# Causal attention, latent attention and a mixture of experts with normalised residuals

A Trainium2 kernel in raw Bass, and a series of changes to it. Each change is traced through the code, then its result is given.

The kernel runs as a series of blocks, each giving the engines in it their own instruction streams, and orders them by counted semaphores. The first blocks load and transpose the inputs and run causal attention over 32 head pairs: the tensor engine projects and scores, the scalar engine applies Tanh and Exp, GPSIMD masks and the vector engine splits operands into high and low parts. A middle block adds, normalises and makes latent queries, keys and values; the next runs latent attention in 16 groups with paired buffers `q_rows`, `k_rows`, `v_cols` and `ow_rows`, and projects through PSUM bank `BX` into `acc`. The last blocks route tokens to eight experts, run Gelu on `HP` banks, accumulate in `hs`, normalise and store the result.

## The inputs

The reference program's inputs, by name, type and shape:

~~~text
L0_attn_states: float32 [4, 1024, 128]
L0_attn_Wq: float32 [128, 1024]
L0_attn_bq: float32 [1024]
L0_attn_Wk: float32 [128, 1024]
L0_attn_bk: float32 [1024]
L0_attn_Wv: float32 [128, 1024]
L0_attn_bv: float32 [1024]
L0_attn_Wo: float32 [1024, 128]
L0_attn_bo: float32 [128]
L0_ffn_q_w: float32 [128, 128]
L0_ffn_q_b: float32 [128]
L0_ffn_k_w: float32 [128, 64]
L0_ffn_k_b: float32 [64]
L0_ffn_v_w: float32 [128, 64]
L0_ffn_v_b: float32 [64]
L0_ffn_o_w: float32 [128, 128]
L0_ffn_o_b: float32 [128]
L0_ffn_router_w: float32 [128, 8]
L0_ffn_router_b: float32 [8]
L0_ffn_w1: float32 [8, 128, 256]
L0_ffn_b1: float32 [8, 256]
L0_ffn_w2: float32 [8, 256, 128]
L0_ffn_b2: float32 [8, 128]
~~~

## The kernel

This version passes the check below. Parts that the changes do not touch are left out, as marked.

~~~python
from contextlib import ExitStack
import concourse.bass as bass
from concourse import mybir
F32 = mybir.dt.float32
F16 = mybir.dt.float16
BF16 = mybir.dt.bfloat16
U32 = mybir.dt.uint32
ALU = mybir.AluOpType
ACT = mybir.ActivationFunctionType
AX = mybir.AxisListType
P = 128
B, S, D = 4, 1024, 128
T = S // P
NT = B * T
HALF = 512
H1, DH = 16, 64
PAIRS = H1 // 2
N1 = B * PAIRS
WSCALE = 64.0
H2, KD = 16, 4
LAT = H2 * KD
GH = 4
GROUPS = H2 // GH
N2 = B * GROUPS
PARTS = 3
PROD = PARTS * PARTS * KD
MAXROW = 64
E, F = 8, 256
FC = F // P
EPS = 1e-5
CAUSAL = [
# ... lines 32 to 37 left out
WIDTH = [1024, 1024, 1024, 1024, 512]
QSLOT, KSLOT, VSLOT, NSLOT = 0, 4, 8, 11
class Steps:
    def __init__(self, eng, sem, per=0, turn=0):
        self.eng, self.sem, self.n, self.turn = eng, sem, 0, turn
        self.base = turn * per
    def done(self, ins):
        self.n += 1
        ins.then_inc(self.sem, 1)
        return self.n
    def now(self, n=None):
        self.eng.wait_ge(self.sem, self.base + (self.n if n is None else n))
def upto(eng, sem, count):
    if not isinstance(count, int) or count > 0:
        eng.wait_ge(sem, count)
def build(nc, states, Wq, bq, Wk, bk, Wv, bv, Wo, bo, q_w, q_b, k_w, k_b, v_w, v_b, o_w, o_b,
          router_w, router_b, w1, b1, w2, b2, out):
    x_dram = states.rearrange("b (t p) d -> p (b t) d", p=P)
    out_dram = out.rearrange("b (t p) d -> p (b t) d", p=P)
    parts_dram = nc.dram_tensor("latent_parts", (B, PARTS, 2 * LAT, S), BF16, kind="Internal").ap()
    with ExitStack() as ctx:
        def sb(name, shape, dt=F32):
            return ctx.enter_context(nc.sbuf_tensor(name, shape, dt))
        def sem(name):
            return ctx.enter_context(nc.semaphore(name))
        apart = sem("apart")
        def wait_apart(eng, semaphore, count):
            if not isinstance(count, int) or count > 0:
                eng.wait_ge(semaphore, count)
                eng.sem_inc(apart, 1)
        psum = ctx.enter_context(nc.psum_tensor("psum", [P, 8 * HALF], F32))
        def bank(n, count=1):
            return psum[:, n * HALF:(n + count) * HALF]
        X = sb("X", [P, NT, D])
        acc = sb("acc", [P, NT, D])
        hs = sb("hs", [P, NT, D])
        ident = sb("ident", [P, P])
        identb = sb("identb", [P, P], BF16)
        stats = sb("stats", [P, NT, 6])
# ... lines 77 to 125 left out
        with nc.Block() as block:
            @block.sync
            def _(sp):
                for b in range(B):
                    sp.dma_start(X[:, b * T:(b + 1) * T, :], x_dram[:, b * T:(b + 1) * T, :]).then_inc(x_in[b], 16)
                HD = D // H2
                for dst, src in ((w_lat[:, 0:LAT], q_w.rearrange("d (h r) -> d h r", r=HD)[:, :, 0:KD]),
                                 (w_lat[:, LAT:], k_w), (w_lv[:, :], v_w), (w_router[:, :], router_w),
                                 (b_lat[LAT:, :], k_b.rearrange("(n a) -> n a", a=1)), (b2_sb[0:E, :], b2),
                                 (b1_in[0:E * FC, :], b1.rearrange("e (c f) -> (e c) f", c=FC))):
                    sp.dma_start(dst, src).then_inc(small_in, 16)
                for h in range(H2):
                    sp.dma_start(b_lat[h * KD:(h + 1) * KD, :], q_b[h * HD:h * HD + KD].rearrange("(n a) -> n a", a=1)
                                 ).then_inc(small_in, 16)
            @block.scalar
            def _(act):
# ... lines 142 to 150 left out
                for dst, src in ((bo_b, bo), (vb_b, v_b), (ob_b, o_b), (rb_b, router_b)):
                    act.dma_start(dst[:, :], src.partition_broadcast(P)).then_inc(small_in, 16)
                act.wait_ge(w_got, 48)
                for t, slot in ((0, QSLOT), (1, KSLOT)):
# ... lines 155 to 160 left out
                                     ACT.Copy, scale=WSCALE).then_inc(whi_done, 1)
                act.wait_ge(b_got, 96)
                nc.scalar.activation(vb_hi[0:64, :], vbias[0:64, :], ACT.Copy, scale=WSCALE).then_inc(whi_done, 1)
                for b in range(B):
                    act.wait_ge(xt_ps, b + 1)
                    nc.scalar.copy(xT_all[:, b, 0, :], bank(2 * b, 2)).then_inc(xt_hi, 1)
                act.wait_ge(biasT_ps, 1)
                act.wait_ge(xt_lo, 1)
                nc.scalar.copy(qk_bias, bank(0)[:, 0:2 * H1].rearrange("p (t h) -> p t h", t=2)).then_inc(a0s, 1)
                nc.scalar.copy(b1T[:, :], bank(0)[:, 2 * H1:2 * H1 + E * FC]).then_inc(a0s, 1)
                act.wait_ge(small_in, 16 * (4 + 7 + H2))
                act.wait_ge(a0s, 2)
            @block.gpsimd
            def _(pool):
                nc.gpsimd.memset(ident[:, :], 0.0).then_inc(consts0, 1)
                pool.wait_ge(consts0, 1)
                nc.gpsimd.affine_select(out=ident[:, :], in_=ident[:, :], compare_op=ALU.not_equal, fill=1.0,
                                        base=0, pattern=[[-1, P]], channel_multiplier=1).then_inc(consts, 1)
                nc.gpsimd.memset(vbias, 0.0).then_inc(consts, 1)
                nc.gpsimd.memset(bias_in, 0.0).then_inc(consts, 1)
                nc.gpsimd.memset(mhalf[:, :], -0.5).then_inc(consts, 1)
                nc.gpsimd.memset(ones, 1.0).then_inc(consts, 1)
                pool.wait_ge(consts, 1)
                nc.gpsimd.tensor_copy(identb[:, :], ident[:, :]).then_inc(consts, 1)
                nc.gpsimd.memset(acc[:, :, :], 0.0).then_inc(consts, 1)
                pool.wait_ge(consts, 7)
                for b in range(B):
                    now = slice(b * T, (b + 1) * T)
                    pool.wait_ge(mv0, b + 1)
                    nc.gpsimd.tensor_scalar(rstd[:, now], mv[:, now, 1], EPS, None, ALU.add).then_inc(p0, 1)
                    pool.wait_ge(p0, b + 1)
                    nc.gpsimd.tensor_tensor(rstd[:, now], rstd[:, now], mhalf[:, now], ALU.pow).then_inc(rstd0, 1)
            @block.vector
            def _(dve):
# ... lines 195 to 235 left out
            def _(pe):
                pe.wait_ge(consts, 1)
                for b in range(B):
                    pe.wait_ge(xn0, b + 1)
                    for t in range(T):
                        last = nc.tensor.transpose(bank(2 * b, 2)[:, t * P:(t + 1) * P], hs[:, b * T + t, :], ident[:, :])
                    last.then_inc(xt_ps, 1)
                pe.wait_ge(b_got, 96)
                pe.wait_ge(xt_lo, 1)
                for t in range(2):
                    last = nc.tensor.transpose(bank(0)[:, t * H1:(t + 1) * H1], bias_in[0:H1, t, :], ident[0:H1, 0:H1])
                pe.wait_ge(small_in, 16 * (4 + 7 + H2))
                last = nc.tensor.transpose(bank(0)[:, 2 * H1:2 * H1 + E * FC], b1_in[0:E * FC, :],
                                           ident[0:E * FC, 0:E * FC])
                last.then_inc(biasT_ps, 1)
# ... lines 251 to 268 left out
        SC = [bank(0, 2), bank(2, 2)]
        PJ = bank(4, 2)
        OUT = [bank(6), bank(7)]
# ... lines 272 to 280 left out
        with nc.Block() as block:
# ... lines 282 to 308 left out
            def _(pe):
                def project(n, j, slot):
                    for half in range(2):
                        o = slot[:, half * HALF:(half + 1) * HALF]
                        at = 4 * (j % 2) + 2 * (j // 2)
                        passes = ((0, 0), (0, 1), (1, 0))
                        for m, (w, x) in enumerate(passes):
                            last = nc.tensor.matmul(o, w_qk[:, at + w, :], xT[:, x, half * HALF:(half + 1) * HALF],
                                                    start=(m == 0), stop=(m == 2))
                    last.then_inc(proj_done, 1)
# ... lines 319 to 360 left out
                def pair(i, first=False, last=False):
                    n = i + 1
                    pe.wait_ge(split_done, 4 * i + 2)
                    scores(0, 0)
                    values(i)
                    pe.wait_ge(split_done, 4 * i + 4)
                    upto(pe, den_read, i)
                    scores(1, 0)
                    for s in range(2):
                        pe.wait_ge(exp_done, 10 * i + 1 + s)
                        scores(s, 1)
                    pe.wait_ge(vals_ready, i + 1)
# ... lines 373 to 376 left out
                    for s in range(2):
                        pe.wait_ge(exp_done, 10 * i + 3 + s)
                        scores(s, 2)
                    context(1)
                    for s in range(2):
                        pe.wait_ge(exp_done, 10 * i + 5 + s)
                        scores(s, 3)
                    context(2)
                    for s in range(2):
                        pe.wait_ge(exp_done, 10 * i + 7 + s)
                        scores(s, 4)
                    if not last:
# ... lines 389 to 395 left out
                    if not last:
                        pe.wait_ge(exp_done, 10 * i + 9)
                        project(n, 1, SC[0])
                    pe.wait_ge(masked, 6 * i + 6)
# ... lines 400 to 403 left out
                    pe.wait_ge(sums_done, i + 1)
                    pe.wait_ge(exp_done, 10 * i + 10)
                    denominators()
                    if not last:
# ... lines 408 to 415 left out
                pe.wait_ge(tanh_done, 3)
                project(0, 3, PJ)
                pair(0, first=True)
                with pe.Fori(1, N1 - 1) as i:
                    pair(i)
                pair(N1 - 1, last=True)
                pe.wait_ge(acc_added, N1 - 1)
                output(N1 - 1)
            @block.scalar
            def _(act):
                def tanh(n, j, slot):
                    act.wait_ge(proj_done, 4 * n + j + 1)
                    wait_apart(act, split_done, 4 * n + j - 1)
                    head = (n % PAIRS) * 2 + j // 2
                    nc.scalar.activation(qk_f32[j % 2], slot, ACT.Tanh, scale=1.0 / WSCALE,
                                         bias=qk_bias[:, j % 2, bass.ds(head, 1)]).then_inc(tanh_done, 1)
                def exp(i, s, g):
                    act.wait_ge(scores_done, 10 * i + 2 * g + s + 1)
                    nc.scalar.activation(probs[s][g], SC[s][:, 0:WIDTH[g]], ACT.Exp,
                                         scale=DH ** -0.5).then_inc(exp_done, 1)
                def pair(i, last=False):
                    upto(act, pv_done, 5 * i)
                    upto(act, sums_done, i)
                    upto(act, den_done, i)
                    exp(i, 0, 0)
                    act.wait_ge(vproj_done, i + 1)
# ... lines 442 to 453 left out
                with act.Fori(1, N1 - 1) as i:
                    pair(i)
                pair(N1 - 1, last=True)
            @block.gpsimd
            def _(pool):
                def keep_causal(v, blocks):
                    return nc.gpsimd.affine_select(out=v, in_=v, compare_op=ALU.is_ge, fill=0.0, base=0,
                                                   pattern=([[0, blocks]] if blocks > 1 else []) + [[1, P]], channel_multiplier=-1)
                def mask(i, s, g):
                    wait_apart(pool, exp_done, 10 * i + 2 * g + s + 1)
                    if g == 4:
                        last = keep_causal(probs[s][g].rearrange("p (a c) -> p a c", a=2)[:, :, 0:P], 2)
                    else:
                        keep_causal(probs[s][g].rearrange("p (a c) -> p a c", a=2)[:, :, 0:P], 2)
                        last = keep_causal(probs[s][g][:, 7 * P:], 1)
                    last.then_inc(masked, 1)
                def pair(i):
                    for s in range(2):
                        mask(i, s, 0)
                    upto(pool, sums_done, i)
                    for s in range(2):
                        pool.wait_ge(exp_done, 10 * i + 5 + s)
                        nc.gpsimd.tensor_tensor(sum_full[s], probs[s][1], probs[s][2], ALU.add).then_inc(full_summed, 1)
                    for g in (3, 4):
                        for s in range(2):
                            mask(i, s, g)
                pair(0)
                with pool.Fori(1, N1) as i:
                    pair(i)
            @block.vector
            def _(dve):
                def split(n, j, steps):
                    s, src = j // 2, qk_f32[j % 2]
                    dve.wait_ge(tanh_done, 4 * n + j + 1)
                    if j % 2 == 0:
                        steps.done(nc.vector.tensor_copy(q_hi[s], src))
                        steps.now()
                        nc.vector.tensor_tensor(q_lo[s], src, q_hi[s], ALU.subtract).then_inc(split_done, 1)
                    else:
                        steps.done(nc.vector.tensor_copy(k_hl[s], src))
                        steps.now()
                        nc.vector.tensor_tensor(k_hl[s][DH:, :], src[DH:, :], k_hl[s][DH:, :],
                                                ALU.subtract).then_inc(split_done, 1)
                def add_output(i):
                    dve.wait_ge(wo_done, i + 1)
# ... lines 499 to 600 left out
        aoT = a3.take(HALF)
        def tiles(v, b, count=T, first=0):
            return v[:, bass.ds(b * T + first, count), :]
        def wide(row, count=T):
            return row.unsqueeze(1).to_broadcast([P, count, row.shape[-1]])
        with nc.Block() as block:
            @block.vector
            def _(dve):
                nc.vector.tensor_tensor(head_rows, ident[:, MAXROW:MAXROW + GH], ident[:, MAXROW + GH:MAXROW + 2 * GH],
                                        ALU.add).then_inc(init3h, 1)
                dve.wait_ge(init3h, 1)
                nc.vector.tensor_tensor(head_rows, head_rows, ident[:, MAXROW + 2 * GH:MAXROW + 3 * GH],
                                        ALU.add).then_inc(init3h, 1)
                with dve.Fori(0, B) as b:
                    steps = Steps(dve, d2, D2, b)
                    def moments(src, turn):
                        for t in range(T):
                            steps.done(nc.vector.bn_stats(stats[:, turn * T + t, :], src[:, t, :]))
                        steps.now()
                        for t in range(T):
                            last = nc.vector.bn_aggr(mv[:, turn * T + t, :], stats[:, turn * T + t, :])
                        last.then_inc(stats2, 1)
                    def normed(dst, src, turn):
                        dve.wait_ge(rstd2, 2 * b + turn + 1)
                        for t in range(T):
                            at = turn * T + t
                            last = nc.vector.tensor_scalar(dst[:, t, :], src[:, t, :], mv[:, at, 0:1],
                                                           rstd[:, at:at + 1], ALU.subtract, ALU.mult)
                        return last
                    a, x = tiles(acc, b), tiles(X, b)
                    nc.vector.tensor_tensor(a, a, wide(bo_b[:, :]), ALU.add).then_inc(attn_sum2, 1)
                    wait_apart(dve, tanh2, b + 1)
                    moments(a, 0)
                    steps.done(normed(a, a, 0))
                    steps.now()
                    steps.done(nc.vector.tensor_tensor(x, x, a, ALU.add))
                    steps.now()
                    moments(x, 1)
                    normed(hs_b, x, 1).then_inc(hs_ready, 1)
                    dve.wait_ge(lv_ps, b + 1)
                    nc.vector.tensor_tensor(tiles(lat_vals, b), bank(4).rearrange("p (t c) -> p t c", t=T),
                                            wide(vb_b[:, :]), ALU.add).then_inc(lv_ready, 1)
                    dve.wait_ge(qk_ready, 2 * b + 2)
                    nc.vector.tensor_tensor(qk_rest, qk, qk_part[0], ALU.subtract).then_inc(rest_ready, 1)
                    dve.wait_ge(part1_ready, b + 1)
                    nc.vector.tensor_tensor(qk_part[2], qk_rest, qk_part[1], ALU.subtract).then_inc(part2_ready, 1)
                    dve.wait_ge(hs_kept, b + 1)
                    for c in range(PARTS):
                        dve.wait_ge(parts_out[c], 16 * (b + 1))
                    assert steps.n == D2, steps.n
            @block.gpsimd
            def _(pool):
                for v in (q_rows[0], q_rows[1], k_rows[0], k_rows[1]):
                    nc.gpsimd.memset(v.rearrange("p j t -> p (j t)").bitcast(F32), 0.0).then_inc(init3, 1)
                for v in ow_rows:
                    nc.gpsimd.memset(v, 0.0).then_inc(init3, 1)
                nc.gpsimd.memset(out_norm, 0.0).then_inc(init3, 1)
                for v in v_cols:
                    nc.gpsimd.memset(v, 0.0).then_inc(init3v, 1)
                pool.wait_ge(init3v, 2)
                for v in v_cols:
                    nc.gpsimd.memset(v[:, :, :, KD:KD + 1], 1.0).then_inc(init3v, 1)
                with pool.Fori(0, B) as b:
                    for turn in range(2):
                        now = slice(turn * T, (turn + 1) * T)
                        wait_apart(pool, stats2, 2 * b + turn + 1)
                        nc.gpsimd.tensor_scalar(rstd[:, now], mv[:, now, 1], EPS, None, ALU.add).then_inc(pow2, 1)
                        pool.wait_ge(pow2, 2 * b + turn + 1)
                        nc.gpsimd.tensor_tensor(rstd[:, now], rstd[:, now], mhalf[:, now], ALU.pow).then_inc(rstd2, 1)
            @block.scalar
            def _(act):
                act.wait_ge(init3, 7)
                act.wait_ge(init3h, 2)
                for v in k_rows:
                    nc.scalar.copy(v[MAXROW:MAXROW + PARTS * GH, :, :],
                                   head_rows[MAXROW:MAXROW + PARTS * GH, :].unsqueeze(2).to_broadcast([PARTS * GH, GH, S])
                                   ).then_inc(init3k, 1)
                with act.Fori(0, B) as b:
                    wait_apart(act, attn_sum2, b + 1)
                    nc.scalar.activation(tiles(acc, b), tiles(acc, b), ACT.Tanh).then_inc(tanh2, 1)
                    act.wait_ge(hs_ready, b + 1)
                    nc.scalar.copy(tiles(hs, b), hs_b).then_inc(hs_kept, 1)
                    act.wait_ge(hsT_ps, b + 1)
                    nc.scalar.copy(hsT, bank(0, 2)).then_inc(hsT_ready, 1)
                    act.wait_ge(qk_ps, b + 1)
                    nc.scalar.activation(qk, bank(2, 2), ACT.Identity, bias=b_lat[:, 0:1]).then_inc(qk_ready, 1)
                    nc.scalar.activation(qk_part[0], bank(2, 2), ACT.Identity, bias=b_lat[:, 0:1]).then_inc(qk_ready, 1)
                    act.wait_ge(rest_ready, b + 1)
                    nc.scalar.copy(qk_part[1], qk_rest).then_inc(part1_ready, 1)
                    act.wait_ge(part2_ready, b + 1)
            @block.tensor
            def _(pe):
                with pe.Fori(0, B) as b:
                    pe.wait_ge(hs_ready, b + 1)
                    for t in range(T):
                        last = nc.tensor.transpose(bank(0, 2)[:, t * P:(t + 1) * P], hs_b[:, t, :], ident[:, :])
                    last.then_inc(hsT_ps, 1)
                    pe.wait_ge(hsT_ready, b + 1)
                    for half in range(2):
                        last = nc.tensor.matmul(bank(2 + half), w_lat[:, :], hsT[:, half * HALF:(half + 1) * HALF],
                                                start=True, stop=True)
                    last.then_inc(qk_ps, 1)
                    for t in range(T):
                        last = nc.tensor.matmul(bank(4)[:, t * LAT:(t + 1) * LAT], hsT[:, t * P:(t + 1) * P], w_lv[:, :],
                                                start=True, stop=True, skip_group_check=True)
                    last.then_inc(lv_ps, 1)
                    pe.wait_ge(qk_ready, 2 * b + 2)
                    pe.wait_ge(lv_ready, b + 1)
            @block.sync
            def _(sp):
                with sp.Fori(0, B) as b:
                    for c, ready in enumerate((qk_ready, part1_ready, part2_ready)):
                        sp.wait_ge(ready, 2 * b + 2 if c == 0 else b + 1)
                        sp.dma_start(parts_dram[bass.ds(b, 1), c, :, :].rearrange("a r t -> (a r) t"),
                                     qk_part[c]).then_inc(parts_out[c], 16)
                for c in range(PARTS):
                    sp.wait_ge(parts_out[c], 16 * B)
        MX = [bank(0, 2), bank(2, 2)]
        TS = [bank(4), bank(5)]
        OT = bank(6)
        BX = bank(7)
# ... lines 722 to 731 left out
        UNITS = T * GH
        D3 = 10
        SPREAD = [0, 0] + [2] * 8 + [3] * 4 + [2] * 2
        assert sum(SPREAD) == UNITS
        def batch_tiles(v, n, first, count):
            if isinstance(n, int):
                at = (n // GROUPS) * T + first
                return v[:, at:at + count, :]
            return v[:, bass.ds((n // GROUPS) * T + first, count), :]
        with nc.Block() as block:
            @block.sync
            def _(sp):
# ... lines 744 to 756 left out
                def load_ow(n, par):
                    at = (n % GROUPS) * GH * KD
                    for j in range(GH):
                        row = at + j * KD
                        src = o_w[row:row + KD, :] if isinstance(n, int) else o_w[bass.ds(row, KD), :]
                        sp.dma_start(ow_rows[par][32 * j:32 * j + KD, :], src).then_inc(ow_in[par], 16)
                def group(n, par, first=False, last=False):
                    if not last:
# ... lines 765 to 778 left out
                group(N2 - 1, 1, last=True)
            @block.gpsimd
            def _(pool):
                def take_values(n, par):
                    at = (n % GROUPS) * GH * KD
                    v = batch_tiles(lat_vals, n, 0, T)
                    v = v[:, :, at:at + GH * KD] if isinstance(n, int) else v[:, :, bass.ds(at, GH * KD)]
                    nc.gpsimd.tensor_copy(v_cols[par][:, :, :, 0:KD], v.rearrange("p t (j d) -> p t j d", d=KD)
                                          ).then_inc(v_ready, 1)
                def turn(n, par):
                    pool.wait_ge(v_ready, n)
                    wait_apart(pool, lpv_done, STEPS3 * (n - 1))
                    nc.gpsimd.memset(q_rows[par][MAXROW:MAXROW + PARTS * GH, :, :].rearrange("p j t -> p (j t)").bitcast(F32),
                                     0.0).then_inc(q_clear, 1)
                    pool.wait_ge(q_clear, n - 1)
                    take_values(n, par)
                for n in range(2):
                    take_values(n, n)
                with pool.Fori(1, N2 // 2) as k:
                    for par in range(2):
                        turn(2 * k + par, par)
            @block.tensor
            def _(pe):
# ... lines 802 to 806 left out
                def values(n, par, u):
# ... lines 808 to 813 left out
                    for j in range(GH):
                        last = nc.tensor.matmul(OT[32 * j:32 * (j + 1), :], v_cols[par][:, kt, j, :], e_probs[u % 2][:, j, :],
                                                start=(kt == 0), stop=(kt == T - 1), skip_group_check=True)
                    last.then_inc(lpv_done, 1)
                def maxima(n, par, m, first=False):
                    qt, j = m // GH, m % GH
                    if m >= 2 or not first:
                        pe.wait_ge(top_done, UNITS * n + m - 1)
                    for h in range(2):
                        last = nc.tensor.matmul(MX[m % 2][:, h * HALF:(h + 1) * HALF],
                                                q_rows[par][:, j, qt * P:(qt + 1) * P],
                                                k_rows[par][:, j, h * HALF:(h + 1) * HALF], start=True, stop=True)
                    last.then_inc(mx_done, 1)
                def turn_tops(n, h, first=False):
                    pe.wait_ge(parts_ready, 2 * n + h + 1)
                    for t in range(4):
                        last = nc.tensor.transpose(BX.bitcast(BF16)[MAXROW:MAXROW + PARTS * GH, t * P:(t + 1) * P],
                                                   top_parts[:, 4 * h + t, :, :].rearrange("p c j -> p (c j)"), identb[:, :])
                    last.then_inc(topT_done, 1)
                def project(n, par, h):
                    pe.wait_ge(ao_ready, 2 * n + h + 1)
                    if h == 0:
                        pe.wait_ge(ow_in[par], 64 * (n // 2 + 1))
                    for t in range(4):
                        last = nc.tensor.matmul(BX[:, t * P:(t + 1) * P], aoT[:, t * P:(t + 1) * P], ow_rows[par],
                                                start=True, stop=True, skip_group_check=True)
                    last.then_inc(proj3_done, 1)
                def group(n, par, first=False, last=False):
                    m = 0
                    for u in range(STEPS3):
                        if u == 0:
                            pe.wait_ge(topT_read, 2 * n + 1)
                        if u == T:
                            pe.wait_ge(topT_read, 2 * n + 2)
                        for j in range(GH):
                            if j == 2:
# ... lines 850 to 856 left out
                        if u == 12:
                            if not last:
                                pe.wait_ge(topT_read, 2 * n + 3)
                            else:
                                pe.wait_ge(proj3_added, 2 * n)
                            project(n, par, 0)
                        if not last:
# ... lines 864 to 870 left out
                        if u == 1:
                            if not first:
                                upto(pe, proj3_added, 2 * n - 1)
                            turn_tops(n, 1)
                        if u == 4 and not first:
                            pe.wait_ge(topT_read, 2 * n + 2)
                            project(n - 1, 1 - par, 1)
                        if u == 10 and not last:
                            if first:
                                pe.wait_ge(topT_read, 2)
                            upto(pe, proj3_added, 2 * n)
                            turn_tops(n + 1, 0)
                pe.wait_ge(qk_in[0], 288)
                for m in range(UNITS):
                    maxima(0, 0, m, first=True)
                    if m == UNITS // 2:
                        turn_tops(0, 0)
                group(0, 0, first=True)
                group(1, 1)
                with pe.Fori(1, N2 // 2 - 1) as k:
                    for par in range(2):
                        group(2 * k + par, par)
                group(N2 - 2, 0)
                group(N2 - 1, 1, last=True)
                values(N2 - 1, 1, STEPS3 - 1)
                pe.wait_ge(proj3_added, 2 * N2 - 1)
                project(N2 - 1, 1, 1)
            @block.scalar
            def _(act):
                def exps(n, u):
                    for j in range(GH):
                        act.wait_ge(t_done, 64 * n + 4 * u + j + 1)
                        if j == 0:
                            if not isinstance(n, int) or n > 0 or u >= 2:
                                act.wait_ge(lpv_done, STEPS3 * n + u - 1)
                        nc.scalar.activation(e_probs[u % 2][:, j, :], TS[j % 2], ACT.Exp, scale=KD ** -0.5
                                             ).then_inc(e_done, 1)
                def top_rows_out(n, par, h):
                    act.wait_ge(topT_done, 2 * n + h + 1)
                    nc.scalar.copy(q_rows[par][MAXROW:MAXROW + PARTS * GH, :, h * HALF:(h + 1) * HALF],
                                   BX.bitcast(BF16)[MAXROW:MAXROW + PARTS * GH, 0:HALF].unsqueeze(1).to_broadcast(
                                       [PARTS * GH, GH, HALF])).then_inc(topT_read, 1)
                def group(n, par, last=False):
                    for u in range(STEPS3):
                        exps(n, u)
                        if u == 2:
                            top_rows_out(n, par, 1)
                        if u == 11 and not last:
                            top_rows_out(n + 1, 1 - par, 0)
                top_rows_out(0, 0, 0)
                group(0, 0)
                group(1, 1)
                with act.Fori(1, N2 // 2 - 1) as k:
                    for par in range(2):
                        group(2 * k + par, par)
                group(N2 - 2, 0)
                group(N2 - 1, 1, last=True)
            @block.vector
            def _(dve):
                def maxima(n, m):
                    dve.wait_ge(mx_done, UNITS * n + m + 1)
                    if m in (0, UNITS // 2):
                        if not isinstance(n, int) or n > 0:
                            dve.wait_ge(parts_ready, 2 * n - 1 + (m > 0))
                    nc.vector.tensor_reduce(tops[:, m:m + 1], MX[m % 2], AX.X, ALU.max).then_inc(top_done, 1)
# ... lines 936 to 949 left out
                def normalise(n, h, steps):
                    dve.wait_ge(lpv_done, STEPS3 * n + T * (h + 1))
                    if not isinstance(n, int) or n > 0 or h > 0:
                        dve.wait_ge(proj3_done, 2 * n + h)
# ... lines 954 to 961 left out
                    steps.now()
                    nc.vector.transpose(aoT, out_norm).then_inc(ao_ready, 1)
                def add(n, h):
                    dve.wait_ge(proj3_done, 2 * n + h + 1)
                    upto(dve, proj3_added, 2 * n + h)
                    v = batch_tiles(acc, n, 4 * h, 4)
                    nc.vector.tensor_tensor(v, BX.rearrange("p (t c) -> p t c", t=4), v, ALU.add).then_inc(proj3_added, 1)
                def group(n, first=False, last=False):
                    steps = Steps(dve, d3, D3, n)
# ... lines 971 to 1025 left out
        with nc.Block() as block:
            @block.sync
            def _(sp):
                sp.dma_start(w1_in, w1.rearrange("e d f -> d e f")).then_inc(w1_got, 16)
                sp.wait_ge(w1_got, 16)
            @block.tensor
            def _(pe):
                with pe.Fori(0, B) as b:
                    pe.wait_ge(m_ready, b + 1)
                    for t in range(T):
                        last = nc.tensor.transpose(bank(0, 2)[:, t * P:(t + 1) * P], m_b[:, t, :], ident[:, :])
                    last.then_inc(mT_ps, 1)
                    pe.wait_ge(mT_ready, b + 1)
                    for t in range(T):
                        last = nc.tensor.matmul(bank(2)[:, t * E:(t + 1) * E], mT_b[:, t * P:(t + 1) * P], w_router[:, :],
                                                start=True, stop=True, skip_group_check=True)
                    last.then_inc(lg_ps, 1)
                    pe.wait_ge(mhi_ready, b + 1)
                    pe.wait_ge(lg_ready, b + 1)
            @block.scalar
            def _(act):
                with act.Fori(0, B) as b:
                    act.wait_ge(mT_ps, b + 1)
                    nc.scalar.copy(mT_b, bank(0, 2)).then_inc(mT_ready, 1)
                    nc.scalar.copy(mT[:, 0, bass.ds(b * S, S)], bank(0, 2)).then_inc(mhi_ready, 1)
                    act.wait_ge(mlo_ready, b + 1)
                    act.wait_ge(lg_ps, b + 1)
                act.wait_ge(w1_got, 16)
                nc.scalar.activation(w1_parts[:, :, 0, :], w1_in, ACT.Copy, scale=WSCALE).then_inc(w1hi, 1)
                act.wait_ge(cen4, 1)
                nc.scalar.activation(logits, logits, ACT.Exp).then_inc(exp4, 1)
# ... lines 1057 to 1101 left out
        HP = [bank(0, 2), bank(2, 2)]
        YP = [bank(4, 2), bank(6, 2)]
# ... lines 1104 to 1108 left out
        with nc.Block() as block:
            @block.sync
            def _(sp):
                def load(e, par):
                    sp.dma_start(w1_e[par], w1_parts[:, bass.ds(e, 1), :, :].rearrange("p a h f -> p (a h) f")
                                 ).then_inc(w1_ready[par], 16)
                    src = w2[bass.ds(e, 1), :, :].rearrange("a (c p) d -> p (a c) d", p=P)
                    sp.dma_start(w2_e[par], src).then_inc(w2_ready[par], 16)
                def next_load(e, par):
                    sp.wait_ge(y_done, B * (e - 1))
                    load(e, par)
                for e in range(2):
                    load(e, e)
                with sp.Fori(1, E // 2) as k:
                    for par in range(2):
                        next_load(2 * k + par, par)
            @block.tensor
            def _(pe):
                def hidden(e, par, b, first):
# ... lines 1128 to 1130 left out
                    for c in range(FC):
                        if not first:
                            pe.wait_ge(gelu_done, FC * (n - 1) + c + 1)
                        for half in range(2):
                            tok = slice(b * S + half * HALF, b * S + (half + 1) * HALF)
                            passes = ((0, 0), (0, 1), (1, 0))
                            for m, (w, x) in enumerate(passes):
                                last = nc.tensor.matmul(HP[c][:, half * HALF:(half + 1) * HALF],
                                                        w1_e[par][:, w, c * P:(c + 1) * P], mT[:, x, tok],
                                                        start=(m == 0), stop=(m == 2))
                        last.then_inc(h_done, 1)
                def output(n, par, slot):
                    pe.wait_ge(gelu_done, FC * (n + 1))
                    if not isinstance(n, int) or n >= 2:
                        pe.wait_ge(y_added, n - 1)
# ... lines 1146 to 1164 left out
                for b in range(B):
# ... lines 1166 to 1171 left out
                    if b < 2:
                        pe.wait_ge(y_added, N4 - 1 + b)
                    else:
                        pe.wait_ge(b2_added, b - 1)
                    for t in range(T):
                        last = nc.tensor.matmul(YP[b % 2][:, t * P:(t + 1) * P], c_rows[0:E, t * P:(t + 1) * P],
                                                b2_sb[0:E, :], start=True, stop=True)
                    last.then_inc(b2_done, 1)
            @block.scalar
            def _(act):
                def unit(e, b):
                    n = B * e + b
                    for c in range(FC):
                        act.wait_ge(h_done, FC * n + c + 1)
                        if c == 0 and (not isinstance(n, int) or n >= 2):
                            act.wait_ge(y_done, n - 1)
                        at = FC * e + c
                        bias = b1T[:, at:at + 1] if isinstance(e, int) else b1T[:, bass.ds(at, 1)]
                        nc.scalar.activation(act_e[b % 2][c], HP[c], ACT.Gelu, scale=1.0 / WSCALE, bias=bias
                                             ).then_inc(gelu_done, 1)
                for e in range(2):
                    for b in range(B):
                        unit(e, b)
                with act.Fori(2, E) as e:
                    for b in range(B):
                        unit(e, b)
                for b in range(B):
                    act.wait_ge(cT_ps, b + 1)
                    if b > 0:
                        act.wait_ge(b2_done, b)
                    nc.scalar.copy(c_rows[0:E, :], HP[0][0:E, :]).then_inc(cT_ready, 1)
            @block.vector
            def _(dve):
                def add(e, b):
                    n = B * e + b
                    dve.wait_ge(y_done, n + 1)
                    if not isinstance(n, int) or n >= B:
                        dve.wait_ge(y_added, n - B + 1)
                    for t in range(b * T, (b + 1) * T):
                        c = cw[:, e, t:t + 1] if isinstance(e, int) else cw[:, bass.ds(e, 1), t]
                        last = nc.vector.scalar_tensor_tensor(hs[:, t, :], YP[b % 2][:, (t % T) * P:(t % T + 1) * P], c,
                                                              hs[:, t, :], ALU.mult, ALU.add)
                    last.then_inc(y_added, 1)
                for b in range(B):
                    add(0, b)
                with dve.Fori(1, E) as e:
                    for b in range(B):
                        add(e, b)
                for b in range(B):
                    dve.wait_ge(b2_done, b + 1)
                    dve.wait_ge(y_added, N4 - B + b + 1)
                    v = hs[:, b * T:(b + 1) * T, :]
                    nc.vector.tensor_tensor(v, YP[b % 2].rearrange("p (t d) -> p t d", t=T), v, ALU.add
                                            ).then_inc(b2_added, 1)
        stats5, pow5, rstd5, out_ready, d5 = sem("stats5"), sem("pow5"), sem("rstd5"), sem("out_ready"), sem("d5")
        stored = sem("stored")
        with nc.Block() as block:
            @block.vector
            def _(dve):
                steps = Steps(dve, d5)
                for b in range(B):
                    norm_stats(dve, steps, lambda t: hs[:, b * T + t, :], b).then_inc(stats5, 1)
                for b in range(B):
                    dve.wait_ge(rstd5, b + 1)
                    for t in range(b * T, (b + 1) * T):
                        last = nc.vector.tensor_scalar(hs[:, t, :], hs[:, t, :], mv[:, t, 0:1], rstd[:, t:t + 1],
                                                       ALU.subtract, ALU.mult)
                    steps.done(last)
                    steps.now()
                    now = slice(b * T, (b + 1) * T)
                    nc.vector.tensor_tensor(X[:, now, :], X[:, now, :], hs[:, now, :], ALU.add).then_inc(out_ready, 1)
            @block.gpsimd
            def _(pool):
                for b in range(B):
                    now = slice(b * T, (b + 1) * T)
                    pool.wait_ge(stats5, b + 1)
                    nc.gpsimd.tensor_scalar(rstd[:, now], mv[:, now, 1], EPS, None, ALU.add).then_inc(pow5, 1)
                    pool.wait_ge(pow5, b + 1)
                    nc.gpsimd.tensor_tensor(rstd[:, now], rstd[:, now], mhalf[:, now], ALU.pow).then_inc(rstd5, 1)
            @block.sync
            def _(sp):
                for b in range(B):
                    now = slice(b * T, (b + 1) * T)
                    sp.wait_ge(out_ready, b + 1)
                    sp.dma_start(out_dram[:, now, :], X[:, now, :]).then_inc(stored, 16)
                sp.wait_ge(stored, 16 * B)
_INS = ["L0_attn_states", "L0_attn_Wq", "L0_attn_bq", "L0_attn_Wk", "L0_attn_bk", "L0_attn_Wv", "L0_attn_bv",
# ... lines 1259 to 1261 left out
def kernel(**inputs):
# ... lines 1263 to 1267 left out
    for name in _INS:
        a = np.ascontiguousarray(inputs[name])
        arrays[f"in_{name}"] = a
        args.append(nc.dram_tensor(f"in_{name}", a.shape, mybir.dt.from_np(a.dtype), kind="ExternalInput").ap())
    out = nc.dram_tensor("out_x", (B, S, D), F32, kind="ExternalOutput").ap()
# ... lines 1273 to 1276 left out
~~~

## The check

Each version is built for the chip and then run in the instruction-level simulator with its race detector on. The run must end, and the outputs must be finite and agree with the reference within bounds. A version can fail by a data race (a PSUM bank conflict among them), a semaphore race, a deadlock, NaN or inf, wrong values, a read of memory that it has not written, or a refusal by the build. The simulator fills memory that was never written with NaN and refuses most reads of bytes that still belong to an earlier tile.

## Change 1, to the kernel above

~~~diff
--- before.py
+++ after.py
@@ -46,7 +46,9 @@
         ins.then_inc(self.sem, 1)
         return self.n
     def now(self, n=None):
-        self.eng.wait_ge(self.sem, self.base + (self.n if n is None else n))
+        self.eng.wait_ge(self.sem, self.count(n))
+    def count(self, n=None):
+        return self.base + (self.n if n is None else n)
 def upto(eng, sem, count):
     if not isinstance(count, int) or count > 0:
         eng.wait_ge(sem, count)
@@ -616,7 +618,7 @@
                     def moments(src, turn):
                         for t in range(T):
                             steps.done(nc.vector.bn_stats(stats[:, turn * T + t, :], src[:, t, :]))
-                        steps.now()
+                        wait_apart(dve, d2, steps.count())
                         for t in range(T):
                             last = nc.vector.bn_aggr(mv[:, turn * T + t, :], stats[:, turn * T + t, :])
                         last.then_inc(stats2, 1)
@@ -634,7 +636,7 @@
                     steps.done(normed(a, a, 0))
                     steps.now()
                     steps.done(nc.vector.tensor_tensor(x, x, a, ALU.add))
-                    steps.now()
+                    wait_apart(dve, d2, steps.count())
                     moments(x, 1)
                     normed(hs_b, x, 1).then_inc(hs_ready, 1)
                     dve.wait_ge(lv_ps, b + 1)
@@ -1182,9 +1184,9 @@
                 def unit(e, b):
                     n = B * e + b
                     for c in range(FC):
-                        act.wait_ge(h_done, FC * n + c + 1)
                         if c == 0 and (not isinstance(n, int) or n >= 2):
                             act.wait_ge(y_done, n - 1)
+                        wait_apart(act, h_done, FC * n + c + 1)
                         at = FC * e + c
                         bias = b1T[:, at:at + 1] if isinstance(e, int) else b1T[:, bass.ds(at, 1)]
                         nc.scalar.activation(act_e[b % 2][c], HP[c], ACT.Gelu, scale=1.0 / WSCALE, bias=bias
~~~

The change adds `count` to `Steps`, turns two `d2` waits in the vector loop into `wait_apart` calls, and in `unit` waits on `y_done` before `h_done`, the latter through `wait_apart`. Two things are to be checked: whether `steps.count()` gives the `d2` value reached once `stats` and `x` are written, and whether both waits in `unit` can be met before Gelu reads `HP[c]` and writes `act_e`.

`done` adds one to `self.n` and hangs one `d2` increment on its instruction; `count` returns `self.base` plus that number. The eight `bn_stats` of `moments(a, 0)` bring it to 8, `normed(a, a, 0)` to 9, the `x` addition to 10, and eight more `bn_stats` to 18, which the closing assert equates with `D2`. So trip `b` waits for 18b + 8, 18b + 10 and 18b + 18. The count carries the loop index, so `not isinstance(count, int)` lets the wait through, and `eng.sem_inc(apart, 1)` comes after it. Each reader follows all of its writers.

In `unit`, `h_done` at FC·n + c + 1 marks the matmuls into `HP[c]`. `act_e[b % 2][c]` was last used by unit n − 2, whose output is counted by `y_done` at n − 1, in the numbering `add` uses. That output needs `gelu_done` at FC·(n − 1), and `hidden` needs FC·(n − 1) + c + 1; units up to n − 1 supply both. The scalar engine signals nothing between its two waits, so either order can be met and Gelu follows both.

Verdict: it passes the check.

Result: the version passed the check.

## Change 2, on top of change 1

~~~diff
--- before.py
+++ after.py
@@ -665,7 +665,7 @@
                 with pool.Fori(0, B) as b:
                     for turn in range(2):
                         now = slice(turn * T, (turn + 1) * T)
-                        wait_apart(pool, stats2, 2 * b + turn + 1)
+                        pool.wait_ge(stats2, 2 * b + turn + 1)
                         nc.gpsimd.tensor_scalar(rstd[:, now], mv[:, now, 1], EPS, None, ALU.add).then_inc(pow2, 1)
                         pool.wait_ge(pow2, 2 * b + turn + 1)
                         nc.gpsimd.tensor_tensor(rstd[:, now], rstd[:, now], mhalf[:, now], ALU.pow).then_inc(rstd2, 1)
@@ -882,6 +882,12 @@
                                 pe.wait_ge(topT_read, 2)
                             upto(pe, proj3_added, 2 * n)
                             turn_tops(n + 1, 0)
+                        if u == 13:
+                            if not last:
+                                pe.wait_ge(topT_read, 2 * n + 3)
+                            else:
+                                pe.wait_ge(proj3_added, 2 * n)
+                            project(n, par, 0)
                 pe.wait_ge(qk_in[0], 288)
                 for m in range(UNITS):
                     maxima(0, 0, m, first=True)
@@ -1184,9 +1190,9 @@
                 def unit(e, b):
                     n = B * e + b
                     for c in range(FC):
+                        act.wait_ge(h_done, FC * n + c + 1)
                         if c == 0 and (not isinstance(n, int) or n >= 2):
                             act.wait_ge(y_done, n - 1)
-                        wait_apart(act, h_done, FC * n + c + 1)
                         at = FC * e + c
                         bias = b1T[:, at:at + 1] if isinstance(e, int) else b1T[:, bass.ds(at, 1)]
                         nc.scalar.activation(act_e[b % 2][c], HP[c], ACT.Gelu, scale=1.0 / WSCALE, bias=bias
~~~

The change adds a `project(n, par, 0)` call at `u == 13` in the tensor `group`, makes the `stats2` wait plain, and puts the `h_done` wait first in `unit`, also plain. Two things are to be checked: whether `rstd` is computed only after `bn_aggr` has written `mv`, and whether `proj3_done` rises once per half, with `BX` kept until `add` has read it.

`moments` ends with eight `bn_aggr` into `mv` and one `last.then_inc(stats2, 1)`, twice per trip of `b`. The plain wait for 2b + turn + 1 names that increment, and the Trainium skill ("PSUM — Partial Sum Buffer") gives VectorE a strict FIFO queue, so `rstd` uses finished `mv`. In `unit` both waits still precede Gelu.

`project` ends with one `proj3_done` increment. `u == 12` already calls `project(n, par, 0)`, and `u == 4` of the next group calls half 1, so 2 stands for both halves of group 0 having read `ow_rows[0]`. The call at `u == 13` of `group(0, 0)` raises the count to 2 on its own. It rewrites the same product in `BX`, because `normalise` holds `aoT` until `lpv_done` is 16.

At 2, `ow_rows[0]` counts as free for `load_ow(2, 0)`. Yet `project(0, 0, 1)` is still ahead in `group(1, 1)`; it waits for `ao_ready` 2 and, with `h` 1, skips the `ow_in` wait. Its read races with the refill.

Verdict: it fails with a data race.

Result: the version failed with a data race.

~~~text
RaceCondition: Single-core race (core 0)
READ(arena) without proper synchronization with prior op WRITE(arena) that updates ow_in0 to 80, but this READ only waited on ow_in0 >= 64. The prior op is SDMA packets on HWDGE queue of SP (qSPDynamicHW) engines 0,1,2,3 (#229 on engine 0).
Prior Instruction I-1971 :  SP DMACopy wait:S[proj3_done]>=2 out=[dt.float32@arena_set+17920:[[37300, 4], [1, 128]]] in=[dt.float32@in_L0_ffn_o_w_set+4096:[[128, 4], [1, 128]]] queue=qSPDynamicHW mode=Copy oob_is_err=True cce_op=AluOpType.bypass single_packet=False ant_dge_precooked=True  update:S[ow_in0]+=16
[cut]
~~~

## Change 3, on top of change 1

~~~diff
--- before.py
+++ after.py
@@ -882,6 +882,12 @@
                                 pe.wait_ge(topT_read, 2)
                             upto(pe, proj3_added, 2 * n)
                             turn_tops(n + 1, 0)
+                        if u == 13:
+                            if not last:
+                                pe.wait_ge(topT_read, 2 * n + 3)
+                            else:
+                                pe.wait_ge(proj3_added, 2 * n)
+                            project(n, par, 0)
                 pe.wait_ge(qk_in[0], 288)
                 for m in range(UNITS):
                     maxima(0, 0, m, first=True)
@@ -1184,9 +1190,9 @@
                 def unit(e, b):
                     n = B * e + b
                     for c in range(FC):
+                        act.wait_ge(h_done, FC * n + c + 1)
                         if c == 0 and (not isinstance(n, int) or n >= 2):
                             act.wait_ge(y_done, n - 1)
-                        wait_apart(act, h_done, FC * n + c + 1)
                         at = FC * e + c
                         bias = b1T[:, at:at + 1] if isinstance(e, int) else b1T[:, bass.ds(at, 1)]
                         nc.scalar.activation(act_e[b % 2][c], HP[c], ACT.Gelu, scale=1.0 / WSCALE, bias=bias
~~~

The change adds a `project(n, par, 0)` call with its own waits at `u == 13` in the tensor `group`, and in `unit` puts a plain `h_done` wait before the `y_done` wait. Two things are to be checked: whether `proj3_done` keeps the count that `normalise` and `add` expect for each write of `BX`, and whether Gelu follows both `h_done` and `y_done`.

The four matmuls of `project` read `ow_rows[par]` and end in one `last.then_inc(proj3_done, 1)`. `normalise` waits for 2n + h and `add` for 2n + h + 1, so 2 means both halves of group 0. `group(0, 0)` already calls `project(0, 0, 0)` at `u == 12`. The repeat at `u == 13` finds `topT_read` 3, `ao_ready` 1 and `ow_in[0]` 64 reached, and makes the count 2. Half 1 comes only at `u == 4` of `group(1, 1)`.

`par` alternates, so `ow_rows[0]` next serves group 2, and `load_ow(2, 0)` may refill it once both reads by group 0 are counted. That count is complete one read early. `project(0, 0, 1)` waits for `ao_ready` 2, while its `ow_in` wait stands under `if h == 0:`. Nothing separates its read from the four DMAs into the buffer.

In `unit`, `h_done` and `y_done` are both waited for before Gelu, with no signal between, so that place holds. The kernel fails by a race on `ow_rows[0]`, where half 1 can meet the weights of group 2.

Verdict: it fails with a data race.

Result: the version failed with a data race.

~~~text
RaceCondition: Single-core race (core 0)
READ(arena) without proper synchronization with prior op WRITE(arena) that updates ow_in0 to 80, but this READ only waited on ow_in0 >= 64. The prior op is SDMA packets on HWDGE queue of SP (qSPDynamicHW) engines 0,1,2,3 (#229 on engine 0).
Prior Instruction I-1973 :  SP DMACopy wait:S[proj3_done]>=2 out=[dt.float32@arena_set+17920:[[37300, 4], [1, 128]]] in=[dt.float32@in_L0_ffn_o_w_set+4096:[[128, 4], [1, 128]]] queue=qSPDynamicHW mode=Copy oob_is_err=True cce_op=AluOpType.bypass single_packet=False ant_dge_precooked=True  update:S[ow_in0]+=16
[cut]
~~~
